# A change to a kernel

A Trainium2 kernel in raw Bass. Each change is traced through the code before it is run; then its result is given, and at the end why.

## The inputs

From the reference program:

~~~python
kernel_name = 'mk_gnn_resnorm_d2_gnn_r64_529e23'
_drawn_inputs = setup_inputs
def setup_inputs(seed: int=0):
    np.random.seed(seed)
    _w = jnp.asarray
    def _rec_inputs():
        import jax
        import jax.numpy as jnp
        _gk = jax.random.key(seed)
        x = -0.0005121 + 1.001 * jax.random.normal(jax.random.fold_in(_gk, 1), (100000, 32), jnp.float32)
        src = jax.random.randint(jax.random.fold_in(_gk, 2), (50000,), 0, 100000, jnp.int32)
        dst = jax.random.randint(jax.random.fold_in(_gk, 3), (50000,), 0, 100000, jnp.int32)
        _o = jnp.argsort(dst, stable=True)
        src = src[_o]
        dst = dst[_o]
        edge_attr_32 = -9.77346e-05 + 0.999888 * jax.random.normal(jax.random.fold_in(_gk, 12), (50000, 32), jnp.float32)
        edge_weight = jax.random.uniform(jax.random.fold_in(_gk, 13), (50000,), jnp.float32, 0.0, 1)
        return (x, src, dst, edge_attr_32, edge_weight)
    x, src, dst, edge_attr_32, edge_weight = _rec_inputs()
    def _L0_gnn_setup():
        import jax, jax.numpy as jnp
        import numpy as np
        N_NODES = 100000
        N_EDGES = 25000
        C = 32
        key = jax.random.key(seed)
        k1, k2, k3, k4 = jax.random.split(key, 4)
        signal = jax.random.normal(k1, (N_NODES, C), dtype=jnp.float32)
        weights = jax.random.uniform(k2, (N_EDGES,), dtype=jnp.float32)
        edge_src = jax.random.randint(k3, (N_EDGES,), 0, N_NODES)
        edge_dst = jax.random.randint(k4, (N_EDGES,), 0, N_NODES)
        return {'signal': signal, 'weights': weights, 'edge_src': edge_src, 'edge_dst': edge_dst, 'itr': 10}
    _L0_gnn_all = _L0_gnn_setup()
    _L0_gnn_in = {k: v for k, v in _L0_gnn_all.items() if k in ()}
    del _L0_gnn_all
    def _L1_gnn_setup():
        import jax, jax.numpy as jnp
        import numpy as np
        N_NODES = 100000
        N_EDGES = 25000
        IN_FEATS = 32
        OUT_FEATS = 32
        key = jax.random.key(seed)
        k1, k2, k3, k4, k5, k6 = jax.random.split(key, 6)
        feat = jax.random.normal(k1, (N_NODES, IN_FEATS), dtype=jnp.float32)
        edgeFeat = jax.random.normal(k2, (N_EDGES, IN_FEATS), dtype=jnp.float32)
        limit = float(np.sqrt(6.0 / (IN_FEATS + OUT_FEATS)))
        weight = jax.random.uniform(k3, (IN_FEATS, OUT_FEATS), dtype=jnp.float32, minval=-limit, maxval=limit)
        bias = jnp.zeros((OUT_FEATS,), dtype=jnp.float32)
        src = jax.random.randint(k4, (N_EDGES,), 0, N_NODES, dtype=jnp.int64)
        dst = jax.random.randint(k5, (N_EDGES,), 0, N_NODES, dtype=jnp.int64)
        return {'feat': feat, 'edgeFeat': edgeFeat, 'weight': weight, 'bias': bias, 'src': src, 'dst': dst}
    _L1_gnn_all = _L1_gnn_setup()
    _L1_gnn_in = {k: v for k, v in _L1_gnn_all.items() if k in ('weight', 'bias')}
    del _L1_gnn_all
    return {'x': x, 'src': src, 'dst': dst, 'edge_attr_32': edge_attr_32, 'edge_weight': edge_weight, 'L1_gnn_weight': _L1_gnn_in['weight'], 'L1_gnn_bias': _L1_gnn_in['bias']}
def setup_inputs(seed=0):
    import zlib
    import numpy as np
    out = dict(_drawn_inputs(seed))
    spreads = {'L1_gnn_bias': (0.0, 0.1)}
    factors = {}
    for name, (base, spread) in spreads.items():
        noise = np.random.default_rng([zlib.crc32(name.encode()), seed]).standard_normal(out[name].shape)
        drawn = base * np.exp(spread * noise) if base else spread * noise
        out[name] = jnp.asarray(drawn.astype(out[name].dtype))
    for name, factor in factors.items():
        out[name] = (out[name] * factor).astype(out[name].dtype)
    return out
~~~

## The kernel

This version passes the check below. Parts that the changes do not touch are left out, as marked.

~~~python
from contextlib import ExitStack
import concourse.bass as bass
from concourse import mybir
ALU = mybir.AluOpType
ACT = mybir.ActivationFunctionType
AX = mybir.AxisListType
F32 = mybir.dt.float32
I32 = mybir.dt.int32
U8 = mybir.dt.uint8
P = 128
EPS = 1e-5
ITERATIONS = 10
SIDE = 512
SORTED = P * SIDE
HALO = 16
GC = 28
RW = 68
# ... lines 18 to 26 left out
GD = 25
HIST = ITERATIONS - 1
BLOCK_COLS = 20
class Count:
    def __init__(self, sem, step=1):
        self.sem, self.step, self.n, self.loops = sem, step, 0, []
    def inc(self, instruction):
        self.n += 1
        return instruction.then_inc(self.sem, self.step)
    def value(self):
        v = self.n * self.step
        for i, per in self.loops:
            v = i * (per * self.step) + v
        return v
    def enter(self, i, per):
        self.loops.append((i, per))
        return self.n
    def leave(self, start, trips):
        _, per = self.loops.pop()
        assert self.n - start == per, (self.n - start, per)
        self.n = start + per * trips
FIRST_BITS = [j for k in range(1, 10) for j in reversed(range(k))]
SORT_NET = [("row", FIRST_BITS)]
# ... lines 50 to 52 left out
def backwards(net):
    return [(kind, list(reversed(bits))) for kind, bits in reversed(net)]
# ... lines 55 to 63 left out
def resnorm_gnn(nc, x, src, dst, edge_attr, edge_weight, weight, bias, out, debug=None):
    N, C = x.shape
    E = src.shape[0]
    LANES = -(-E // SIDE)
    ROWS = LANES * SIDE
    FULL, REST = E // SIDE, E % SIDE
    NC_ = 392
    NG = NC_ // GC
    assert P * NC_ == ROWS and ROWS <= SORTED and ROWS - E > 0 and T * P <= 65024 and C == 32
    AW = C + 1
    HC = CAPS[AR][0] + CAPS[BR][0]
    assert HC == P
    DROWS = 16
    BLOCK = P * DROWS
    NB = N // BLOCK
    TAILP = (N - NB * BLOCK) // DROWS
    BUFS = 4
    assert NB % BUFS == 0 and NB * BLOCK + TAILP * DROWS == N
    def scratch(name, shape, dt):
        kind = "ExternalOutput" if debug and name in debug else "Internal"
        return nc.dram_tensor(name, shape, dt, kind=kind).ap()
    rec_d = scratch("rec_d", [ROWS, RW], F32)
    dstp_d = scratch("dstp_d", [HALO + SORTED + HALO], I32)
    merged_d = scratch("merged_d", [HALO + 2 * SORTED + HALO], F32)
    joined_d = scratch("joined_d", [2 * SORTED], F32)
    srcs_d = scratch("srcs_d", [HALO + SORTED + HALO], F32)
    tab_d = [scratch(f"tab{k}_d", [P * HC, C], F32) for k in range(HIST)]
# ... lines 91 to 96 stand in the diff
        def psum(name, shape, dt):
            return ctx.enter_context(nc.psum_tensor(name, shape, dt))
        def sem(name):
            return ctx.enter_context(nc.semaphore(name))
        ARENA = 52000
        arena = sb("arena", [P, ARENA], F32)
        ident = sb("ident", [P, P], F32)
        small = sb("small", [P, 64], F32)
        small_i = sb("small_i", [P, 8], I32)
        wblk = sb("wblk", [P, P], F32)
        bias_b = sb("bias_b", [P, C], F32)
        flags = sb("flags", [1, 2], I32)
        e_idx = sb("e_idx", [P, SIDE], I32)
        def part(start, shape, dt=F32, tile=None):
            size = 1
            for n in shape:
# ... lines 113 to 116 left out
            if len(shape) == 2:
                v = v.rearrange("p (a b) -> p a b", a=shape[0])
            if len(shape) == 3:
                v = v.rearrange("p (a b c) -> p a b c", a=shape[0], b=shape[1])
            return v
        class Room:
            def __init__(self, at, end):
                self.at, self.end = at, end
            def take(self, shape, dt=F32):
                size = 1
                for n in shape:
                    size *= n
                start, self.at = self.at, self.at + size
                assert self.at <= self.end, (self.at, self.end)
                return part(start, shape, dt)
        early = Room(0, ARENA)
        masks_s = early.take([136 * (SIDE // 2) // 4]).bitcast(U8)
        masks_m = early.take([17 * SIDE // 4]).bitcast(U8)
        row_s = [early.take([SIDE]) for _ in range(2)]
        row_m = [early.take([2 * SIDE]) for _ in range(2)]
        col_t = [early.take([2 * SIDE]) for _ in range(2)]
        src_i = early.take([SIDE], I32)
# ... lines 139 to 144 stand in the diff
        counts = early.take([4 * DEGS, SIDE])
        before_counts = Room(early.at - 4 * DEGS * SIDE, early.at)
        wide_v = before_counts.take([2 * SIDE + 2 * HALO])
        wide_i = before_counts.take([2 * SIDE + 2 * HALO], I32)
        wide_tag = before_counts.take([2 * SIDE + 2 * HALO])
        node_v = before_counts.take([SIDE + 2 * HALO])
        node_i = before_counts.take([SIDE + 2 * HALO], I32)
        node_act = before_counts.take([SIDE + 2 * HALO])
# ... lines 153 to 157 left out
        dst_h = before_counts.take([SIDE + 2 * HALO], I32)
        is_read = early.take([SIDE])
        cls = early.take([SIDE])
        group = early.take([SIDE])
        group_first = early.take([SIDE])
        layer = early.take([SIDE])
        edge_at = early.take([SIDE])
        active = early.take([SIDE])
        real = early.take([SIDE])
        rank = early.take([SIDE])
        pos = early.take([SIDE])
        tmp = [early.take([SIDE]) for _ in range(3)]
        tmp_i = [early.take([SIDE], I32) for _ in range(3)]
        ones = early.take([SIDE])
        rec4 = early.take([SIDE, 4])
        totals = early.take([4 * DEGS])
        region_n = early.take([4 * DEGS])
        region_h = early.take([4 * DEGS])
        group_off = early.take([4 * DEGS])
        faults = early.take([32])
        upper = early.take([P])
        all_ones = early.take([P])
        sentinel = early.take([6, HALO])
# ... lines 181 to 186 stand in the diff
        f_un = later.take([max(CAPS[AU][0], CAPS[BU][0]), C])
        u_buf = later.take([COLS_OF[AR], C])
        hist_b = [later.take([BLOCK_COLS, HIST * C]) for _ in range(2)]
        stat = [later.take([max(CAPS[AU][0], CAPS[BU][0])]) for _ in range(3)]
        assert COLS_OF[BR] <= COLS_OF[AR]
        last = Room(0, ARENA)
        attr = last.take([DC, C])
        dst_w = last.take([DC + 1], I32)
        dst_f = last.take([DC + 1])
        src_w = last.take([DC], I32)
        goes = last.take([DC], I32)
# ... lines 198 to 200 left out
        got = [last.take([GD, AW]) for _ in range(2)]
        put = [last.take([GD, C]) for _ in range(2)]
# ... lines 203 to 205 left out
        runs = [last.take([C, GD + 1]) for _ in range(2)]
        def dense_tiles(start, h, shapes):
            size = sum(s[0] * (s[1] if len(s) > 1 else 1) for s in shapes.values())
            at, t = start + h * size, {}
            for name, shape in shapes.items():
                t[name] = part(at, shape)
                at += shape[0] * (shape[1] if len(shape) > 1 else 1)
            return t, at
        norm_shapes = {"y": [DROWS, C], "sq": [DROWS, C], "sum": [DROWS], "mean": [DROWS], "var": [DROWS],
# ... lines 215 to 217 left out
        for h in range(2):
            t, end1 = dense_tiles(HB_AT, h, {**norm_shapes, "o": [DROWS, AW]})
            d1.append(t)
        assert end1 <= HB_AT + 2 * BLOCK_COLS * HIST * C
        for h in range(BUFS):
            t, end2 = dense_tiles(last.at, h, {**norm_shapes, "x": [DROWS, AW], "agg": [DROWS, C], "f": [DROWS, C]})
# ... lines 224 to 246 left out
        s_hstored = [sem(f"hidden_rows_{h}_stored") for h in range(2)]
# ... lines 248 to 255 left out
        s_rec4d = sem("record_tails_stored")
        s_flags = sem("flags_written")
# ... lines 258 to 290 left out
        s_weights = sem("weights_loaded")
        s_sumin = [sem(f"sums_{h}_loaded") for h in range(BUFS)]
        s_x1in = [sem(f"layer0_rows_{h}_loaded") for h in range(BUFS)]
        s_biased = sem("bias_added")
        s_centred = sem("last_block_centred")
        s_squared = sem("last_block_squared")
        s_lvar = sem("last_block_variance_ready")
        s_lstd = sem("last_block_deviation_ready")
# ... lines 299 to 309 stand in the diff
        core_w = slice(HALO, HALO + 2 * SIDE)
        core_n = slice(HALO, HALO + SIDE)
        def linear(tensor, start, pitch, rows, width):
            return bass.AP(tensor.tensor, start, [[pitch, rows], [1, width]])
        def rec_cols(c0, c1, lo, hi):
            return rec[:, c0:c1, lo:hi]
        def rows_of_class(k, lo=0, hi=None):
# ... lines 317 to 335 left out
        def _(sp):
# ... lines 337 to 342 left out
            spilled = Count(s_spilled, 16)
            sp.wait_ge(s_clear, 1)
            sp.dma_start(src_i[0:FULL], src[0:FULL * SIDE].rearrange("(p c) -> p c", c=SIDE)).then_inc(s_src, 16)
            sp.dma_start(src_i[FULL:FULL + 1, 0:REST], src[FULL * SIDE:E].rearrange("(o c) -> o c", o=1)).then_inc(s_src, 16)
            FG, RG = E // NC_, E % NC_
            for a, ids in enumerate((dst, src)):
                sp.dma_start(gx[0:FG, a], ids[0:FG * NC_].rearrange("(p c) -> p c", c=NC_)).then_inc(s_gx, 16)
                sp.dma_start(gx[FG:FG + 1, a, 0:RG], ids[FG * NC_:E].rearrange("(o c) -> o c", o=1)).then_inc(s_gx, 16)
            sp.dma_start(dst_i[0:FULL], dst[0:FULL * SIDE].rearrange("(p c) -> p c", c=SIDE)).then_inc(s_dst, 16)
            sp.dma_start(dst_i[FULL:FULL + 1, 0:REST], dst[FULL * SIDE:E].rearrange("(o c) -> o c", o=1)).then_inc(s_dst, 16)
            sp.dma_start(root_w[0:FULL], edge_weight[0:FULL * SIDE].rearrange("(p c) -> p c", c=SIDE)).then_inc(s_wgt, 16)
            sp.dma_start(root_w[FULL:FULL + 1, 0:REST],
                         edge_weight[FULL * SIDE:E].rearrange("(o c) -> o c", o=1)).then_inc(s_wgt, 16)
# ... lines 356 to 359 left out
            ends(merged_d, sentinel[0:1, 0], sentinel[0:1, 1], 2 * SORTED)
            ends(srcs_d, sentinel[0:1, 1], sentinel[0:1, 2], SORTED)
            ends(dstp_d, sentinel_i[0:1, 0], sentinel_i[0:1, 1], SORTED)
            sp.wait_ge(s_dst, 32)
            sp.dma_start(dstp_d[HALO:HALO + SORTED].rearrange("(p c) -> p c", p=P), dst_i).then_inc(s_dstp, 16)
            sp.wait_ge(s_dstp, 16)
            sp.wait_ge(s_spilled, spilled.n * 16)
            sp.dma_start(dst_h, linear(dstp_d, 0, SIDE, P, NODE)).then_inc(s_dsth, 16)
            middle = merged_d[HALO:HALO + 2 * SORTED]
# ... lines 369 to 371 left out
            refill(wide_v, linear(merged_d, 0, 2 * SIDE, P, WIDE))
# ... lines 373 to 375 left out
            spill(3, srcs_d[HALO:HALO + SORTED].rearrange("(p c) -> p c", p=P), tmp[2])
            spilled.n += 1
            refill(node_v, linear(srcs_d, 0, SIDE, P, NODE))
            spill(4, middle.rearrange(by_lane, a=2, p=P), row_m[len(MERGE_NET[2][1]) % 2].rearrange("p (a c) -> p a c", a=2))
            spilled.n += 1
            refill(wide_b, linear(merged_d, 0, 2 * SIDE, P, WIDE))
            spill(5, joined_d.rearrange("(p c) -> p c", p=P), wide_a[:, core_w])
            spilled.n += 1
# ... lines 384 to 389 stand in the diff
                         zero_rows[0:80].rearrange("p a b -> p (a b)").unsqueeze(1)
                         .to_broadcast([80, pieces, 25 * C])).then_inc(s_aggd, 16)
            ahead = 0
            def publish(k, iteration):
                off = 0 if k == AR else CAPS[AR][0]
                n = CAPS[k][0]
                sp.wait_ge(s_ahead, ahead)
                sp.dma_start(tab_d[iteration].rearrange("(p c) f -> p c f", p=P)[:, off:off + n, :],
# ... lines 398 to 409 left out
            FD, RD = E // NC_, E % NC_
            sp.dma_start(attr[0:FD, NEAR:DC].rearrange("p c f -> p (c f)"),
                         edge_attr[0:FD * NC_].rearrange("(p c) f -> p (c f)", c=NC_)).then_inc(s_wide, 16)
            sp.dma_start(attr[FD:FD + 1, NEAR:NEAR + RD].rearrange("p c f -> p (c f)"),
                         edge_attr[FD * NC_:E].rearrange("(o c) f -> o (c f)", o=1)).then_inc(s_wide, 16)
            sp.dma_start(attr[1:P, 0:NEAR].rearrange("p c f -> p (c f)"),
                         bass.AP(edge_attr.tensor, (NC_ - NEAR) * C, [[NC_ * C, P - 1], [1, NEAR * C]])).then_inc(s_wide, 16)
            sp.dma_start(dst_w, linear(dstp_d, HALO - NEAR, NC_, P, DC + 1)).then_inc(s_wide, 16)
            sp.dma_start(src_w[0:FD, NEAR:DC], src[0:FD * NC_].rearrange("(p c) -> p c", c=NC_)).then_inc(s_wide, 16)
            sp.dma_start(src_w[FD:FD + 1, NEAR:NEAR + RD], src[FD * NC_:E].rearrange("(o c) -> o c", o=1)).then_inc(s_wide, 16)
            sp.dma_start(src_w[1:P, 0:NEAR], bass.AP(src.tensor, NC_ - NEAR, [[NC_, P - 1], [1, NEAR]])).then_inc(s_wide, 16)
            half = sp.value_load(flags[0:1, 1:2], min_val=0, max_val=1) * N
            def load_sums(h, np_, lo):
                sp.dma_start(d2[h]["agg"][0:np_].rearrange("p a b -> p (a b)"),
                             agg_d[bass.ds(half + lo, np_ * DROWS), :].rearrange("(p r) f -> p (r f)", r=DROWS)
# ... lines 425 to 434 left out
            with sp.Fori(1, NB // BUFS) as i:
# ... lines 436 to 447 left out
        def _(pool):
            nc.gpsimd.iota(place, [[1, SIDE]], base=0, channel_multiplier=SIDE,
# ... lines 450 to 454 left out
            nc.gpsimd.affine_select(out=ident[:], in_=ident[:], compare_op=ALU.not_equal, fill=1.0, base=0,
# ... lines 456 to 459 left out
            for g in range(NG):
                h = g % 2
                if g >= 2:
                    pool.wait_ge(s_hstored[h], (g // 2) * 16)
                for c in range(GC):
                    for a in range(2):
                        nc.gpsimd.indirect_dma_start(
# ... lines 467 to 472 stand in the diff
            pool.wait_ge(s_index, 1)
            def records(k, lo, hi):
                for c in range(COL0[k] + lo, COL0[k] + hi):
                    nc.gpsimd.indirect_dma_start(
                        rec[:, c, :], None, rec_d, bass.IndirectOffsetOnAxis(ap=e_idx[:, c:c + 1], axis=0),
                        bounds_check=ROWS - 1, oob_is_err=False).then_inc(s_rec[k], 16)
            def read_index(c):
                return bass.IndirectOffsetOnAxis(ap=rec[:, c, 65:66].bitcast(I32), axis=0)
            def round_of(it):
                for c in range(COL0[AR], COL0[AR] + COLS_OF[AR]):
                    nc.gpsimd.indirect_dma_start(rec[:, c, 0:C], None, tab_d[it], read_index(c),
                                                 bounds_check=P * HC - 1, oob_is_err=False).then_inc(s_round, 16)
            def history(b):
                h = b % 2
                pool.wait_ge(s_fill, b + 1)
                for col, n, at in block_layers(b):
                    for c in range(n):
                        nc.gpsimd.indirect_dma_start(hist_b[h][:, at + c, :], None, hist_d, read_index(col + c),
                                                     bounds_check=P * HC - 1, oob_is_err=False).then_inc(s_hgot[h], 16)
            def new_rows(k):
                for c in range(COL0[k], COL0[k] + CAPS[k][0]):
                    nc.gpsimd.indirect_dma_start(
                        x1_d[0:N], bass.IndirectOffsetOnAxis(ap=rec[:, c, 66:67].bitcast(I32), axis=0),
                        rec[:, c, C:2 * C + 1], None, bounds_check=N - 1, oob_is_err=False).then_inc(s_putd, 16)
# ... lines 497 to 526 left out
            pool.sem_inc(s_gone, 1)
            pool.wait_ge(s_didx, 1)
            pool.wait_ge(s_aggd, 16)
            def fetch(g):
# ... lines 531 to 533 left out
                for c in range(GD):
                    nc.gpsimd.indirect_dma_start(
                        got[h][:, c, :], None, x1_d[0:N],
                        bass.IndirectOffsetOnAxis(ap=src_w[:, g * GD + c:g * GD + c + 1], axis=0),
                        bounds_check=N - 1, oob_is_err=False).then_inc(s_got[h], 16)
            def deliver(g):
                h = g % 2
                pool.wait_ge(s_sums, g + 1)
                for c in range(GD):
                    nc.gpsimd.indirect_dma_start(
                        agg_d[0:N], bass.IndirectOffsetOnAxis(ap=goes[:, g * GD + c:g * GD + c + 1], axis=0),
                        put[h][:, c, :], None, bounds_check=N - 1, oob_is_err=False).then_inc(s_sumd[h], 16)
# ... lines 546 to 563 left out
        def _(act):
# ... lines 565 to 567 left out
            act.dma_start(bias_b[:], bias.rearrange("(o f) -> o f", o=1).to_broadcast([P, C])).then_inc(s_weights, 16)
            act.wait_ge(s_wgt, 32)
            nc.scalar.activation(root_w, root_w, ACT.Sqrt).then_inc(s_root, 1)
            for g in range(NG):
                h = g % 2
                act.wait_ge(s_hland[h], (g // 2 + 1) * 2 * GC * 16)
                act.dma_start(rec_d.rearrange("(p c) f -> p c f", p=P)[:, g * GC:(g + 1) * GC, 0:2 * C],
                              hidden[h]).then_inc(s_hstored[h], 16)
# ... lines 576 to 611 left out
            def fill_history(b):
# ... lines 613 to 615 left out
                for col, n, at in block_layers(b):
                    nc.scalar.activation(
                        hist_b[h][:, at:at + n, :].rearrange("p c (k f) -> p c k f", f=C),
                        rec[:, col:col + n, 0:C].unsqueeze(2).to_broadcast([P, n, HIST, C]), ACT.Copy).then_inc(s_copied, 1)
                    fills.n += 1
                act.wait_ge(s_copied, fills.n)
                act.sem_inc(s_fill, 1)
# ... lines 623 to 637 left out
            act.sem_inc(s_sumc, 2)
# ... lines 639 to 644 left out
            def square_and_root(hs, np_, base):
                for h in hs:
                    act.wait_ge(s_centred, base + (h + 1))
                    nc.scalar.activation(d2[h]["sq"][0:np_], d2[h]["y"][0:np_], ACT.Square).then_inc(s_squared, 1)
# ... lines 649 to 672 left out
        def _(pe):
# ... lines 674 to 714 left out
            pe.sem_inc(s_mm, BUFS)
# ... lines 716 to 724 left out
        def _(v):
            V = nc.vector
            done = Count(s_dve)
            def settle():
                v.sem_inc(s_settled, 1)
            def step(instruction):
                done.inc(instruction)
                v.wait_ge(s_dve, done.value())
# ... lines 733 to 746 left out
            v.sem_inc(s_clear, 1)
            v.sem_inc(s_mmfree, BUFS)
# ... lines 749 to 754 left out
            def halves(t, bit, width):
                return t[:, 0:width].rearrange("p (a h b) -> p a h b", h=2, b=1 << bit)
# ... lines 757 to 772 left out
            def turn(target, kind, width):
                v.sem_inc(s_toturn, 1)
# ... lines 775 to 790 left out
            def sort(masks=None):
                width, n, at = SIDE, 0, 0
# ... lines 793 to 830 left out
            def bounce():
                v.sem_inc(s_spill, 1)
                bounces.n += 1
                v.wait_ge(s_refill, bounces.value())
# ... lines 835 to 867 left out
            moved = row_s[len(SORT_NET[-1][1]) % 2]
# ... lines 869 to 903 left out
            v.sem_inc(s_ask, 1)
# ... lines 905 to 926 left out
            v.sem_inc(s_ask, 1)
# ... lines 928 to 931 left out
            v.sem_inc(s_flags, 1)
# ... lines 933 to 959 left out
            step(V.tensor_scalar(tmp[1], slots, 0.5, float(FAR), ALU.is_lt, ALU.mult))
            step(V.scalar_tensor_tensor(rec4[:, :, 1:2].bitcast(I32), slots.unsqueeze(2), -1.0, tmp[1].unsqueeze(2),
                                        ALU.add, ALU.add))
            v.wait_ge(s_root, 1)
            done.inc(V.tensor_copy(rec4[:, :, 0:1], root_w.unsqueeze(2)))
            done.inc(V.tensor_copy(rec4[:, :, 3:4].bitcast(I32), dst_i.unsqueeze(2)))
            step(V.tensor_scalar(tmp[1], src_i, 0.0, float(FAR), ALU.is_lt, ALU.mult))
            step(V.scalar_tensor_tensor(rec4[:, :, 2:3].bitcast(I32), src_i.unsqueeze(2), 0.0, tmp[1].unsqueeze(2),
                                        ALU.max, ALU.add))
            v.sem_inc(s_rec4, 1)
            tail = slice(96, P)
            step(V.tensor_scalar(tmp[0][tail], place[tail], -float(E), None, ALU.add))
            step(V.tensor_copy(tmp[1][tail], tmp[0][tail]))
            for r in range(NGR):
                step(V.tensor_scalar(tmp[2][tail], tmp[0][tail], region_h[tail, r:r + 1], region_n[tail, r:r + 1],
                                     ALU.is_ge, ALU.mult))
                step(V.tensor_tensor(tmp[1][tail], tmp[1][tail], tmp[2][tail], ALU.add))
            step(V.tensor_tensor(pos[tail], pos[tail], tmp[1][tail], ALU.subtract))
# ... lines 978 to 980 left out
            step(V.tensor_scalar(edge_at, edge_at, float(E), None, ALU.min))
            step(V.tensor_scalar(tmp[0], pos, 32512.0, None, ALU.is_lt))
# ... lines 983 to 987 left out
            step(V.tensor_copy(tmp_i[1], edge_at))
            step(V.tensor_scalar(tmp_i[0], tmp_i[0], 16, None, ALU.logical_shift_left))
            step(V.tensor_tensor(tmp_i[0], tmp_i[0], tmp_i[1], ALU.bitwise_or))
            step(V.tensor_scalar(tmp[0], tmp[0], -2.0, 1.0, ALU.mult, ALU.add))
            step(V.tensor_tensor(row_s[0], tmp_i[0].bitcast(F32), tmp[0], ALU.mult))
            sort()
            turn(col_t[0], "row", SIDE)
# ... lines 995 to 1000 stand in the diff
                v.wait_ge(s_hstored[h], NG // 2 * 16)
            step(V.memset(zero_rows, 0.0))
            v.sem_inc(s_zero, 1)
            for h in range(2):
                step(V.memset(d1[h]["o"][:, :, C:AW], 1.0))
            v.sem_inc(s_go1, 1)
            def weights_of(c0, n):
                return rec_cols(c0, c0 + n, 64, 65).to_broadcast([P, n, C])
            def iterate(k, lo, layers, ends_of):
                n0 = layers[0][1]
                own = rows_of_class(k, lo, lo + n0)
                for col, n, at in layers:
                    done.inc(V.tensor_tensor(u_buf[:, at:at + n, :], ends_of(col, n, at), own[:, 0:n, :], ALU.subtract))
                v.wait_ge(s_dve, done.value())
                for col, n, at in layers:
                    done.inc(V.scalar_tensor_tensor(u_buf[:, at:at + n, :], u_buf[:, at:at + n, :], 0.0,
                                                    weights_of(col, n), ALU.max, ALU.mult))
                v.wait_ge(s_dve, done.value())
# ... lines 1019 to 1037 left out
            def finish(k):
# ... lines 1039 to 1041 left out
                def bc(a, lo, hi):
                    return a[:, lo:hi].unsqueeze(2).to_broadcast([P, hi - lo, C])
# ... lines 1044 to 1058 left out
                v.sem_inc(s_lvar0, 1)
# ... lines 1060 to 1064 left out
                v.sem_inc(s_made, 1)
            def norm_steps(u, np_, target, n):
                def bc(a):
                    return a[0:np_].unsqueeze(2).to_broadcast([np_, DROWS, C])
                def centre():
# ... lines 1070 to 1072 left out
                    step(V.tensor_tensor(u["sq"][0:np_], u["y"][0:np_], u["y"][0:np_], ALU.mult))
                    step(V.tensor_reduce(u["var"][0:np_], u["sq"][0:np_], AX.X, ALU.add))
                    v.sem_inc(s_var, 1)
                def norm():
# ... lines 1077 to 1079 left out
                    v.sem_inc(s_res, 1)
# ... lines 1081 to 1096 left out
            v.sem_inc(s_ahead, 1)
            begin(BR)
            for it in range(ITERATIONS):
# ... lines 1100 to 1103 left out
                if it < HIST:
                    v.sem_inc(s_ahead, 1)
# ... lines 1106 to 1126 left out
            for it in range(1, ITERATIONS):
# ... lines 1128 to 1132 left out
                if it < HIST:
                    v.sem_inc(s_ahead, 1)
# ... lines 1135 to 1137 left out
            for b, (lo, hi) in enumerate(UN_BLOCKS):
# ... lines 1139 to 1149 left out
                v.sem_inc(s_hwant[h], 1)
# ... lines 1151 to 1158 left out
            v.sem_inc(s_cleared1, 1)
# ... lines 1160 to 1167 left out
            v.sem_inc(s_didx, 1)
            step(v.tensor_tensor_scan(in_deg, d_same[:, 0:DC], d_same[:, 0:DC], 0.0, ALU.mult, ALU.add))
            step(V.tensor_scalar(in_deg, in_deg, 1.0, None, ALU.add))
            v.sem_inc(s_dvar, 1)
            v.wait_ge(s_dstd, 1)
            step(V.reciprocal(in_deg, in_deg))
            for g in range(DC // GD):
                h = g % 2
                cols = slice(g * GD, (g + 1) * GD)
# ... lines 1177 to 1182 left out
                v.sem_inc(s_taken, 1)
# ... lines 1184 to 1189 left out
                v.sem_inc(s_sums, 1)
# ... lines 1191 to 1198 left out
            def blocks(i, np_, hs):
                def bc(a):
                    return a[0:np_].unsqueeze(2).to_broadcast([np_, DROWS, C])
# ... lines 1202 to 1210 left out
                v.sem_inc(s_mmfree, len(hs))
                ends = each(hs, lambda u, h: V.tensor_scalar(u["mean"][0:np_], u["sum"][0:np_], 1.0 / C, None,
                                                             ALU.mult), ends)
                for h in hs:
                    u = d2[h]
                    v.wait_ge(s_dve, ends[h])
                    V.tensor_tensor(u["y"][0:np_], u["y"][0:np_], bc(u["mean"]), ALU.subtract).then_inc(s_centred, 1)
                for h in hs:
                    u = d2[h]
                    v.wait_ge(s_squared, i * BUFS + (h + 1))
                    V.tensor_reduce(u["var"][0:np_], u["sq"][0:np_], AX.X, ALU.add).then_inc(s_lvar, 1)
# ... lines 1222 to 1225 left out
                for h in hs:
# ... lines 1227 to 1230 left out
                    V.tensor_tensor(u["f"][0:np_], u["y"][0:np_], bc(u["rstd"]), ALU.mult).then_inc(s_lres, 1)
# ... lines 1232 to 1241 left out
def kernel(**inputs):
# ... lines 1243 to 1252 left out
    shape = arrays["in_x_dram"].shape
# ... lines 1254 to 1257 left out
~~~

## The check

Each version is built for the chip and then run in the instruction-level simulator with its race detector on. The run must end, and the outputs must be finite and agree with the reference within bounds. A version can fail by a data race, a semaphore race, a deadlock, NaN or inf, wrong values, a read of memory that it has not written, or a refusal by the build. The simulator fills memory that was never written with NaN and refuses most reads of bytes that still belong to an earlier tile.

## Change 1, to the kernel above

~~~diff
--- before.py
+++ after.py
@@ -91,6 +91,13 @@
     hist_d = scratch("hist_d", [P * HC, HIST * C], F32)
     x1_d = scratch("x1_d", [2 * N, AW], F32)
     agg_d = scratch("agg_d", [2 * N, C], F32)
+    gkey_d = scratch("gkey_d", [2, 2 * SORTED], F32)
+    gedge_d = scratch("gedge_d", [2, SORTED], I32)
+    gpair_d = scratch("gpair_d", [P, 2 * SIDE], F32)
+    gswap_d = scratch("gswap_d", [P, 2 * SIDE], F32)
+    gval_d = scratch("gval_d", [2 * SORTED, C], F32)
+    glen_d = scratch("glen_d", [2 * SORTED], F32)
+    gtab_d = scratch("gtab_d", [N, C], F32)
     with ExitStack() as ctx:
         def sb(name, shape, dt):
             return ctx.enter_context(nc.sbuf_tensor(name, shape, dt))
@@ -139,6 +146,7 @@
         dst_i = early.take([SIDE], I32)
         root_w = early.take([SIDE])
         place = early.take([SIDE])
+        early_free = early.at
         wide_same = early.take([2 * SIDE + 2 * HALO + 1])
         wide_a = early.take([2 * SIDE + 2 * HALO])
         wide_b = early.take([2 * SIDE + 2 * HALO])
@@ -181,6 +189,31 @@
         sentinel_i = part(early.at - 2 * HALO, [2, HALO], I32)
         gx = early.take([2, NC_], I32)
         hidden = [early.take([GC, 2 * C]) for _ in range(2)]
+        GW = 128
+        ahead_of = Room(early_free, ARENA)
+        g_key = ahead_of.take([2, SIDE])
+        g_other = ahead_of.take([2, SIDE])
+        g_place = ahead_of.take([SIDE], I32)
+        g_bits = [ahead_of.take([SIDE], I32) for _ in range(2)]
+        g_tmp = [ahead_of.take([SIDE]) for _ in range(3)]
+        g_mask = ahead_of.take([SIDE // 4]).bitcast(U8)
+        g_src = ahead_of.take([SIDE], I32)
+        g_dst = ahead_of.take([SIDE], I32)
+        g_put = ahead_of.take([SIDE], I32)
+        g_edge = ahead_of.take([SIDE], I32)
+        g_w = ahead_of.take([SIDE])
+        g_len = ahead_of.take([SIDE])
+        g_keys = ahead_of.take([SIDE + 2])
+        g_val = ahead_of.take([SIDE, C])
+        g_rows = [ahead_of.take([GW, AW]) for _ in range(2)]
+        g_recs = g_val.rearrange("p a b -> p (a b)")[:, 0:GW * RW].rearrange("p (a b) -> p a b", b=RW)
+        GR = 50
+        GP = 125
+        GT = N // (GP * GR)
+        g_x = g_rows[0].rearrange("p a b -> p (a b)")[:, 0:GR * C].rearrange("p (a b) -> p a b", b=C)
+        g_t = g_rows[1].rearrange("p a b -> p (a b)")[:, 0:GR * C].rearrange("p (a b) -> p a b", b=C)
+        g_o = g_val.rearrange("p a b -> p (a b)")[:, 0:GR * AW].rearrange("p (a b) -> p a b", b=AW)
+        assert GT * GP * GR == N
         later = Room(0, ARENA)
         rec = later.take([T, RW])
         f_read = later.take([HC, C])
@@ -299,11 +332,19 @@
         s_lres = sem("last_block_result_ready")
         s_lresd = [sem(f"last_block_{h}_stored") for h in range(BUFS)]
         s_settled = sem("dve_wait_ended")
+        s_spgate = sem("sp_gate_passed")
         s_sumt = sem("sums_turned")
         s_sumc = sem("turned_sums_copied")
         s_mm = sem("products_ready")
         s_mmfree = sem("products_read")
         s_gate = sem("pool_gate_passed")
+        s_gstep = sem("general_step_done")
+        s_gask = sem("general_transfer_wanted")
+        s_gmoved = sem("general_transfer_landed")
+        s_gans = sem("general_transfer_done")
+        s_gwant = sem("general_rows_wanted")
+        s_gland = sem("general_rows_moved")
+        s_ghave = sem("general_rows_done")
         block = ctx.enter_context(nc.Block())
         WIDE = 2 * SIDE + 2 * HALO
         NODE = SIDE + 2 * HALO
@@ -384,6 +425,69 @@
             refill(row_m[0].rearrange("p (a c) -> p a c", a=2), joined_d.rearrange(by_lane, a=2, p=P))
             sp.wait_ge(s_rec4, 1)
             sp.dma_start(rec_d[:, 2 * C:RW].rearrange("(p c) f -> p c f", c=SIDE), rec4[0:LANES]).then_inc(s_rec4d, 16)
+            def request(*transfers):
+                sp.wait_ge(s_gask, 1)
+                sp.sem_clear(s_gask)
+                for target, source in transfers:
+                    sp.dma_start(target, source).then_inc(s_gmoved, 16)
+                    sp.wait_ge(s_gmoved, 16)
+                    sp.sem_clear(s_gmoved)
+                sp.sem_inc(s_gans, 1)
+            def side_keys(a, tile, shift=0, width=SIDE):
+                return (tile, bass.AP(gkey_d.tensor, a * 2 * SORTED + shift, [[SIDE, P], [1, width]]))
+            def sort_pairs(a):
+                for k in range(1, 17):
+                    for j in reversed(range(k)):
+                        if j >= 9:
+                            by_pair = "(a h b) c -> a h b c"
+                            there = gswap_d.rearrange(by_pair, h=2, b=1 << (j - 9))
+                            here = gpair_d.rearrange(by_pair, h=2, b=1 << (j - 9))
+                            request((gpair_d, g_key.rearrange("p a b -> p (a b)")),
+                                    (there[:, 0], here[:, 1]), (there[:, 1], here[:, 0]),
+                                    (g_other.rearrange("p a b -> p (a b)"), gswap_d))
+                request((gkey_d[a, 0:SORTED].rearrange("(p c) -> p c", p=P), g_key[:, 0]),
+                        (gedge_d[a].rearrange("(p c) -> p c", p=P), g_edge))
+            def join_runs(a):
+                for d in range(16):
+                    request((gval_d[0:SORTED].rearrange("(p c) f -> p c f", p=P), g_val),
+                            (glen_d[0:SORTED].rearrange("(p c) -> p c", p=P), g_len),
+                            side_keys(a, g_tmp[1], 1 << d),
+                            (g_tmp[2], linear(glen_d, 1 << d, SIDE, P, SIDE)))
+                    for q in range(SIDE // GW):
+                        request((g_rows[0].rearrange("p a b -> p (a b)")[:, 0:GW * C],
+                                 linear(gval_d, ((1 << d) + q * GW) * C, SIDE * C, P, GW * C)))
+            sp.wait_ge(s_rec4d, 16)
+            sp.wait_ge(s_flags, 1)
+            sp.sem_inc(s_spgate, 1)
+            general = sp.value_load(flags[0:1, 1:2], min_val=0, max_val=1)
+            with sp.If(general != 0):
+                upper_half = [gkey_d[a, SORTED:2 * SORTED].rearrange("(p c) -> p c", p=P) for a in range(2)]
+                request((upper_half[0], g_tmp[0]), (upper_half[1], g_tmp[0]),
+                        (gval_d[SORTED:2 * SORTED].rearrange("(p c) f -> p c f", p=P), g_val),
+                        (glen_d[SORTED:2 * SORTED].rearrange("(p c) -> p c", p=P), g_tmp[1]),
+                        (agg_d[N:2 * N].rearrange("(p c) f -> p (c f)", p=GP)[:, 0:N // GP * C // 2],
+                         g_val.rearrange("p a b -> p (a b)")[0:GP, 0:N // GP * C // 2]),
+                        (agg_d[N:2 * N].rearrange("(p c) f -> p (c f)", p=GP)[:, N // GP * C // 2:N // GP * C],
+                         g_val.rearrange("p a b -> p (a b)")[0:GP, 0:N // GP * C // 2]),
+                        (gtab_d.rearrange("(p c) f -> p (c f)", p=GP), x.rearrange("(p c) f -> p (c f)", p=GP)))
+                for a in range(2):
+                    sort_pairs(a)
+                request((g_edge, gedge_d[0].rearrange("(p c) -> p c", p=P)))
+                request((g_keys[:, 1:SIDE + 1], gkey_d[0, 0:SORTED].rearrange("(p c) -> p c", p=P)),
+                        (g_keys[1:P, 0:1], bass.AP(gkey_d.tensor, SIDE - 1, [[SIDE, P - 1], [1, 1]])))
+                with sp.Fori(0, ITERATIONS):
+                    join_runs(0)
+                with sp.Fori(0, GT) as i:
+                    request((g_x[0:GP].rearrange("p a b -> p (a b)"),
+                             x[bass.ds(i * (GP * GR), GP * GR), :].rearrange("(p r) f -> p (r f)", r=GR)),
+                            (g_t[0:GP].rearrange("p a b -> p (a b)"),
+                             gtab_d[bass.ds(i * (GP * GR), GP * GR), :].rearrange("(p r) f -> p (r f)", r=GR)))
+                    request((x1_d[bass.ds(i * (GP * GR) + N, GP * GR), :].rearrange("(p r) f -> p (r f)", r=GR),
+                             g_o[0:GP].rearrange("p a b -> p (a b)")))
+                request((g_edge, gedge_d[1].rearrange("(p c) -> p c", p=P)))
+                request((g_keys[:, 1:SIDE + 1], gkey_d[1, 0:SORTED].rearrange("(p c) -> p c", p=P)),
+                        (g_keys[1:P, 0:1], bass.AP(gkey_d.tensor, 2 * SORTED + SIDE - 1, [[SIDE, P - 1], [1, 1]])))
+                join_runs(1)
             sp.wait_ge(s_zero, 1)
             pieces = N // (80 * 25)
             sp.dma_start(agg_d[0:N].rearrange("(p k r) f -> p k (r f)", p=80, k=pieces),
@@ -467,6 +571,43 @@
                             hidden[h][:, c, a * C:(a + 1) * C], None, x,
                             bass.IndirectOffsetOnAxis(ap=gx[:, a, g * GC + c:g * GC + c + 1], axis=0)
                         ).then_inc(s_hland[h], 16)
+            def general_rows(*moves):
+                pool.wait_ge(s_gwant, 1)
+                pool.sem_clear(s_gwant)
+                for tile, number, table, n, is_store in moves:
+                    width = tile.shape[1]
+                    for c in range(width):
+                        at = bass.IndirectOffsetOnAxis(ap=number[:, c:c + 1], axis=0)
+                        if is_store:
+                            nc.gpsimd.indirect_dma_start(table, at, tile[:, c], None, bounds_check=n - 1,
+                                                         oob_is_err=False).then_inc(s_gland, 16)
+                        else:
+                            nc.gpsimd.indirect_dma_start(tile[:, c], None, table, at, bounds_check=n - 1,
+                                                         oob_is_err=False).then_inc(s_gland, 16)
+                    pool.wait_ge(s_gland, width * 16)
+                    pool.sem_clear(s_gland)
+                pool.sem_inc(s_ghave, 1)
+            pool.wait_ge(s_flags, 1)
+            pool.sem_inc(s_gate, 1)
+            general = pool.value_load(flags[0:1, 1:2], min_val=0, max_val=1)
+            with pool.If(general != 0):
+                quarters = [slice(q * GW, (q + 1) * GW) for q in range(SIDE // GW)]
+                for q in quarters:
+                    general_rows((g_recs, g_edge[:, q], rec_d, ROWS, False))
+                with pool.Fori(0, ITERATIONS):
+                    for q in quarters:
+                        general_rows((g_rows[0][:, :, 0:C], g_dst[:, q], gtab_d, N, False),
+                                     (g_rows[1][:, :, 0:C], g_src[:, q], gtab_d, N, False))
+                    for q in quarters:
+                        general_rows((g_rows[0][:, :, 0:C], g_src[:, q], gtab_d, N, False))
+                        general_rows((g_val[:, q], g_put[:, q], gtab_d, N, True))
+                general_rows((g_len.unsqueeze(2), g_put, x1_d.rearrange("n (f o) -> (n f) o", o=1), 2 * N * AW, True))
+                for q in quarters:
+                    general_rows((g_recs, g_edge[:, q], rec_d, ROWS, False))
+                for q in quarters:
+                    general_rows((g_rows[0], g_src[:, q], x1_d, 2 * N, False),
+                                 (g_rows[1][:, :, 0:C], g_edge[:, q], edge_attr, E, False))
+                general_rows((g_val, g_put, agg_d, 2 * N, True))
             pool.wait_ge(s_rec4d, 16)
             for h in range(2):
                 pool.wait_ge(s_hstored[h], NG // 2 * 16)
@@ -995,6 +1136,162 @@
             step(V.tensor_scalar(e_idx[:].rearrange("q (p b) -> q b p", b=4),
                                  col_t[0][:, 0:SIDE].bitcast(I32).rearrange("q (b p) -> q b p", b=4),
                                  0xFFFF, None, ALU.bitwise_and))
+            def gstep(instruction):
+                instruction.then_inc(s_gstep, 1)
+                v.wait_ge(s_gstep, 1)
+                v.sem_clear(s_gstep)
+            def transfer():
+                v.sem_inc(s_gask, 1)
+                v.wait_ge(s_gans, 1)
+                v.sem_clear(s_gans)
+            def move_rows():
+                v.sem_inc(s_gwant, 1)
+                v.wait_ge(s_ghave, 1)
+                v.sem_clear(s_ghave)
+            def sort_pairs():
+                gstep(V.tensor_copy(g_key[:, 1], place))
+                for k in range(1, 17):
+                    for j in reversed(range(k)):
+                        if j >= 9:
+                            transfer()
+                        else:
+                            for t in range(2):
+                                s, o = halves(g_key[:, t], j, SIDE), halves(g_other[:, t], j, SIDE)
+                                gstep(V.tensor_copy(o[:, :, 0, :], s[:, :, 1, :]))
+                                gstep(V.tensor_copy(o[:, :, 1, :], s[:, :, 0, :]))
+                        gstep(V.tensor_scalar(g_bits[0], g_place, j, None, ALU.logical_shift_right))
+                        gstep(V.tensor_scalar(g_bits[1], g_place, k, None, ALU.logical_shift_right))
+                        gstep(V.tensor_tensor(g_bits[0], g_bits[0], g_bits[1], ALU.bitwise_xor))
+                        gstep(V.tensor_scalar(g_bits[0], g_bits[0], 1, None, ALU.bitwise_and))
+                        gstep(V.tensor_copy(g_tmp[2], g_bits[0]))
+                        gstep(V.tensor_tensor(g_tmp[0], g_other[:, 0], g_key[:, 0], ALU.is_equal))
+                        gstep(V.tensor_tensor(g_tmp[1], g_other[:, 1], g_key[:, 1], ALU.is_lt))
+                        gstep(V.tensor_tensor(g_tmp[1], g_tmp[1], g_tmp[0], ALU.mult))
+                        gstep(V.tensor_tensor(g_tmp[0], g_other[:, 0], g_key[:, 0], ALU.is_lt))
+                        gstep(V.tensor_tensor(g_tmp[0], g_tmp[0], g_tmp[1], ALU.add))
+                        gstep(V.tensor_tensor(g_mask, g_tmp[0], g_tmp[2], ALU.not_equal))
+                        for t in range(2):
+                            gstep(V.copy_predicated(g_key[:, t], g_mask, g_other[:, t]))
+                gstep(V.tensor_scalar(g_key[:, 1], g_key[:, 1], float(ROWS - 1), None, ALU.min))
+                gstep(V.tensor_copy(g_edge, g_key[:, 1]))
+                transfer()
+            def join_runs(op):
+                gstep(V.memset(g_len, 1.0))
+                for d in range(16):
+                    transfer()
+                    gstep(V.tensor_tensor(g_tmp[0], g_keys[:, 1:SIDE + 1], g_tmp[1], ALU.is_equal))
+                    gstep(V.tensor_tensor(g_tmp[2], g_tmp[2], g_tmp[0], ALU.mult))
+                    gstep(V.tensor_tensor(g_len, g_len, g_tmp[2], ALU.add))
+                    for q in range(SIDE // GW):
+                        cols = slice(q * GW, (q + 1) * GW)
+                        transfer()
+                        near = g_rows[0].rearrange("p a b -> p (a b)")[:, 0:GW * C].rearrange("p (a b) -> p a b", b=C)
+                        gstep(V.tensor_tensor(near, near, g_tmp[0][:, cols].unsqueeze(2).to_broadcast([P, GW, C]),
+                                              ALU.mult))
+                        gstep(V.tensor_tensor(g_val[:, cols], g_val[:, cols], near, op))
+            def inverse_root(y, value, t0, t1):
+                gstep(V.tensor_scalar(y.bitcast(I32), value.bitcast(I32), 1, None, ALU.logical_shift_right))
+                gstep(V.tensor_scalar(y.bitcast(I32), y.bitcast(I32), -1.0, float(0x5f3759df), ALU.mult, ALU.add))
+                for _ in range(5):
+                    gstep(V.tensor_tensor(t0, y, y, ALU.mult))
+                    gstep(V.tensor_tensor(t0, t0, value, ALU.mult))
+                    gstep(V.tensor_scalar(t0, t0, -0.5, 1.5, ALU.mult, ALU.add))
+                    gstep(V.tensor_tensor(y, y, t0, ALU.mult))
+            def side_of(a):
+                transfer()
+                gstep(V.memset(g_keys[:, 0:1], -1.0))
+                transfer()
+                for q in range(SIDE // GW):
+                    cols = slice(q * GW, (q + 1) * GW)
+                    move_rows()
+                    gstep(V.tensor_copy(g_w[:, cols].unsqueeze(2), g_recs[:, :, 64:65]))
+                    gstep(V.tensor_scalar(g_src[:, cols].unsqueeze(2), g_recs[:, :, 66:67].bitcast(I32), float(N - 1), None,
+                                          ALU.min))
+                    gstep(V.tensor_scalar(g_dst[:, cols].unsqueeze(2), g_recs[:, :, 67:68].bitcast(I32), float(N - 1), None,
+                                          ALU.min))
+                gstep(V.tensor_tensor(g_tmp[0], g_keys[:, 1:SIDE + 1], g_keys[:, 0:SIDE], ALU.is_equal))
+                gstep(V.tensor_scalar(g_tmp[1], g_keys[:, 1:SIDE + 1], float(N), None, ALU.is_ge))
+                gstep(V.tensor_tensor(g_tmp[0], g_tmp[0], g_tmp[1], ALU.max))
+                gstep(V.tensor_scalar(g_tmp[0], g_tmp[0], float(1 << 23), None, ALU.mult))
+            def put_at(scale, offset):
+                gstep(V.tensor_scalar(g_tmp[1], g_keys[:, 1:SIDE + 1], scale, offset, ALU.mult, ALU.add))
+                gstep(V.tensor_tensor(g_put, g_tmp[1], g_tmp[0], ALU.max))
+            def narrow(tile):
+                return tile[:, :, 0:C]
+            v.wait_ge(s_rec4d, 16)
+            for h in range(2):
+                v.wait_ge(s_hstored[h], NG // 2 * 16)
+            settle()
+            general = v.value_load(flags[0:1, 1:2], min_val=0, max_val=1)
+            with v.If(general != 0):
+                quarters = [slice(q * GW, (q + 1) * GW) for q in range(SIDE // GW)]
+                gstep(V.memset(g_tmp[0], -9.0))
+                gstep(V.memset(g_tmp[1], 0.0))
+                gstep(V.memset(g_val, 0.0))
+                transfer()
+                gstep(V.tensor_copy(g_place, place))
+                gstep(V.tensor_scalar(g_tmp[0], src_i, 0.0, 131071.0, ALU.is_lt, ALU.mult))
+                gstep(V.tensor_tensor(g_key[:, 0], src_i, g_tmp[0], ALU.max))
+                sort_pairs()
+                gstep(V.tensor_copy(g_key[:, 0], dst_i))
+                sort_pairs()
+                side_of(0)
+                put_at(1.0, 0.0)
+                settle()
+                with v.Fori(0, ITERATIONS):
+                    for q in quarters:
+                        move_rows()
+                        gstep(V.tensor_tensor(narrow(g_rows[0]), narrow(g_rows[0]), narrow(g_rows[1]), ALU.subtract))
+                        gstep(V.scalar_tensor_tensor(g_val[:, q], narrow(g_rows[0]), 0.0,
+                                                     g_w[:, q].unsqueeze(2).to_broadcast([P, GW, C]), ALU.max, ALU.mult))
+                    join_runs(ALU.max)
+                    for q in quarters:
+                        move_rows()
+                        gstep(V.tensor_tensor(g_val[:, q], g_val[:, q], narrow(g_rows[0]), ALU.add))
+                        move_rows()
+                    settle()
+                gstep(V.tensor_scalar(g_tmp[0], g_put, float(1 << 23), float(1 << 23), ALU.is_ge, ALU.mult))
+                put_at(float(AW), float(N * AW + C))
+                settle()
+                with v.Fori(0, GT):
+                    transfer()
+                    y, sq, o = g_x[0:GP], g_t[0:GP], g_o[0:GP]
+                    sums = [g_w[0:GP, k * GR:(k + 1) * GR] for k in range(5)]
+                    def bc(a):
+                        return a.unsqueeze(2).to_broadcast([GP, GR, C])
+                    gstep(V.tensor_tensor(y, y, sq, ALU.add))
+                    gstep(V.tensor_reduce(sums[0], y, AX.X, ALU.add))
+                    gstep(V.tensor_scalar(sums[0], sums[0], 1.0 / C, None, ALU.mult))
+                    gstep(V.tensor_tensor(y, y, bc(sums[0]), ALU.subtract))
+                    gstep(V.tensor_tensor(sq, y, y, ALU.mult))
+                    gstep(V.tensor_reduce(sums[1], sq, AX.X, ALU.add))
+                    gstep(V.tensor_scalar(sums[1], sums[1], 1.0 / C, EPS, ALU.mult, ALU.add))
+                    inverse_root(sums[2], sums[1], sums[3], sums[4])
+                    gstep(V.memset(o[:, :, C:AW], 1.0))
+                    gstep(V.tensor_tensor(o[:, :, 0:C], y, bc(sums[2]), ALU.mult))
+                    transfer()
+                    settle()
+                gstep(V.tensor_copy(g_tmp[1], g_len))
+                inverse_root(g_len, g_tmp[1], g_tmp[0], g_tmp[2])
+                move_rows()
+                side_of(1)
+                put_at(1.0, float(N))
+                gstep(V.tensor_scalar(g_src, g_src, float(N), None, ALU.add))
+                gstep(V.tensor_scalar(g_edge, g_edge, float(E - 1), None, ALU.min))
+                for q in quarters:
+                    move_rows()
+                    gstep(V.tensor_tensor(g_rows[0][:, :, 0:C], g_rows[0][:, :, 0:C],
+                                          g_rows[0][:, :, C:AW].to_broadcast([P, GW, C]), ALU.mult))
+                    gstep(V.tensor_tensor(g_val[:, q], g_rows[0][:, :, 0:C], narrow(g_rows[1]), ALU.add))
+                join_runs(ALU.add)
+                gstep(V.tensor_copy(g_tmp[1], g_len))
+                inverse_root(g_len, g_tmp[1], g_tmp[0], g_tmp[2])
+                for q in quarters:
+                    gstep(V.tensor_tensor(g_val[:, q], g_val[:, q],
+                                          g_len[:, q].unsqueeze(2).to_broadcast([P, GW, C]), ALU.mult))
+                move_rows()
+                gstep(V.tensor_scalar(e_idx[:], place, float(ROWS - 1), None, ALU.min))
+                settle()
             v.sem_inc(s_index, 1)
             v.wait_ge(s_rec4d, 16)
             for h in range(2):
~~~

### Trace

1. The hunks in order.
- Scratch: seven DRAM tensors `gkey_d` to `gtab_d`.
- SBUF: `early_free` marks the arena offset after `place`, and Room `ahead_of` holds the `g_*` tiles up to `ARENA`.
- Semaphores: `s_spgate` and seven `s_g*`.
- SP: waits on `s_rec4d` and `s_flags`, a load of `flags[0:1, 1:2]`, and an `If` body of requests.
- Pool: a wait on `s_flags`, `sem_inc(s_gate, 1)`, the same load, and an `If` body of indirect transfers.
- Vector: helpers, waits on `s_rec4d` and `s_hstored`, `settle()`, a load and an `If` body, all before `v.sem_inc(s_index, 1)`.

2. Does `ahead_of` fit? Before `early_free`, in 4-byte words: masks_s 136*256/4 = 8704, masks_m 17*512/4 = 2176, row_s 1024, row_m 2048, col_t 2048, and src_i, dst_i, root_w and place 2048. That makes 18048, which leaves 33952.
The new tiles: g_key 1024, g_other 1024, g_place 512, g_bits 1024, g_tmp 1536, g_mask 128, six tiles of 512 = 3072, g_keys 514, g_val 16384, g_rows 2*128*33 = 8448. The sum is 33666 words, or 134664 bytes of 135808. It ends at 51714, 286 words (1144 bytes) short of 52000, so `assert self.at <= self.end` holds. The arena itself does not grow.

3. Views: `g_recs` needs 128*68 = 8704 of 16384 words. `g_x` needs 1600 of 4224, and `g_o` 50*33 = 1650. GT = 100000 // 6250 = 16, and 16*6250 = 100000, so the assert holds. These views start at partition 0.

4. Which way does the branch go on the drawn inputs? The passing code already computes `half = sp.value_load(flags[0:1, 1:2], ...) * N` and loads sums from `agg_d[half + lo]`. The printed code before the change zeroes only `agg_d[0:N]` and delivers into `agg_d[0:N]`. With flag 1 the old kernel would have read the unwritten rows N to 2N and met NaN. It passed, so the flag is 0 here, unless a left-out line fills those rows. The bodies are therefore built but skipped at run time.

5. Are the flag bytes ordered before each load? The vector engine writes them in left-out lines that end with `v.sem_inc(s_flags, 1)`. SP and Pool each wait on `s_flags` >= 1, then issue a `sem_inc`, then load. The vector engine is the writer; its `step` waits on `s_dve` after completion, though the exact flag write is not printed. Its load comes after `settle()`. No later write of flags is printed.

6. Can the new waits form a cycle? Pool finishes its gather loop first and then waits on `s_flags`. Next in the old code came its wait on `s_rec4d`, which needs SP, which needs `s_rec4`, which the vector engine raises after `s_flags`. The new Pool wait is thus implied by an old one. SP's wait on `s_rec4d` is for its own DMA, issued just above, and `s_flags` precedes `s_rec4`, already waited on.
The vector waits added ahead of `s_index`: `s_rec4d` comes from SP and does not need `s_index`. `s_hstored[h]` needs 7 stores per h (NG = 14, value 112), issued by Activation after Pool's gathers. Pool issues those before its wait on `s_index`. Activation first waits on `s_wgt` and runs the sqrt, which needs nothing from `s_index`. No cycle.

7. Does the skip leave semaphores unbalanced? All `s_gask`, `s_gans`, `s_gwant`, `s_ghave`, `s_gmoved`, `s_gland` and `s_gstep` operations sit inside the three bodies, and all three test the same word. With flag 0 none of them executes. Outside the bodies only `s_spgate`, `s_gate` and `s_settled` gain increments. No printed line waits on any of them; left-out lines might.

8. Do the helper bodies pair up if run? `sort_pairs` requests once for each j >= 9 (k = 10 gives j = 9; k = 16 gives j = 15 down to 9) and once at the end, on both sides. `join_runs` makes 1 + 4 requests for each of 16 d on both. `side_of` has two transfers against SP's `g_edge` and `g_keys` requests. Pool's iteration makes 4 row answers, then 8, and the vector engine asks 4, then 8. After the loop comes one for `g_len`, then 4, 4 and 1, equal to the asks. The pairing agrees.

9. Does the build accept the DMAs? The farthest `gval_d` read starts at (32768 + 384)*32 = 1060864, and 127*16384 + 4096 more ends at 3145728, under 4194304. The `gkey_d` read with a = 1 and shift 32768 ends at 131072 + 32768 + 65536 = 229376, under 262144.
The `gswap_d` split with b = 64 gives a = 1 and matching shapes. The zero fill takes 12800 words per partition on 125 partitions, within `g_val`. The `gtab_d` copy has rows of 25600 elements, 102400 bytes. The Trainium skill's DMA page on descriptors treats rows over 64 KiB as troublesome only where no divisor fits a descriptor; 25600 has many. Nothing is cast: `g_edge` and `gedge_d` are both I32. None of these transfers touches PSUM.

10. Are the vector operands legal? Shifts and XOR act on I32 tiles, the shifts with integer immediates, like the existing `logical_shift_left` by 16. `g_mask` is U8 of 512 elements, matching `g_key[:, t]`. `g_rows[0][:, :, C:AW].to_broadcast([P, GW, C])` has the form of `weights_of`. `inverse_root` bitcasts F32 slices of equal width. The two-input operations read SBUF tiles that all start at partition 0, so the differing-quadrant condition does not arise.
Pool's store table `x1_d.rearrange("n (f o) -> (n f) o", o=1)` takes a one-element column `[P, 1]`. Its bound 2*N*AW - 1 = 6599999 is under 2^23, so the float indices are exact.

11. Could the overlap with `rec4`, `hidden` and `gx` corrupt the usual path? The `g_*` tiles lie over them, but every write is inside the skipped bodies. `e_idx` keeps the value from the `bitwise_and` step, because its overwrite is also inside the body. The waits before `settle()` only add ordering for the later reuse of the arena.

12. Semaphore count: eight more, against the 256 on the core, of which some are reserved. The full list is partly left out, so the total cannot be formed. The visible names stay below the limit.

13. Weighing: the run-time effect with flag 0 is three flag loads, three branches and waits already implied. The riskiest new access is Pool's load of `flags`, closed by `pool.wait_ge(s_flags, 1)` followed by `pool.sem_inc(s_gate, 1)`. The remaining risk is a build refusal somewhere in the large unexecuted bodies, or an unseen waiter on `s_gate` or `s_settled`. The forecast is that the version passes.

Verdict before the run: it passes the check (chance of passing: 77 in 100).

### Result

The version was refused by the build.

~~~text
ValueError: Your last dimension for gkey_d ap.ap=[[512, 127]] isn't contiguous! This results in O(n) DMAs for 1 element each. Fix or silence with `dma_start(..., allow_slow_non_contiguous=True)` or `with nc.allow_non_contiguous_dma(reason=...)`, which add [1, 1] padding
  line 1552, in kernel: resnorm_gnn(nc, *args)
  line 376, in resnorm_gnn: @block.sync
  line 476, in _: request((g_keys[:, 1:SIDE + 1], gkey_d[0, 0:SORTED].rearrange("(p c) -> p c", p=P)),
  line 432, in request: sp.dma_start(target, source).then_inc(s_gmoved, 16)
~~~

## Trying a fix

The message rejects a `gkey_d` access pattern `[[512, 127]]` in the `request` that loads `g_keys`. Change 1 added its second pair: `bass.AP(gkey_d.tensor, SIDE - 1, [[SIDE, P - 1], [1, 1]])`, with SIDE = 512 and P - 1 = 127. The last dimension counts one element; the message's pattern shows it dropped, leaving 127 single elements 512 apart. The request for side 1 repeats the slip at offset `2 * SORTED + SIDE - 1`. A repair can put the key before each partition's first key into column 0 through contiguous runs. Partition p needs elements p*512 - 1 to p*512 + 511, so partitions 1 to 127 can each read one run of 513 into columns 0 to 512. Partition 0 has no predecessor: it loads 512 keys from column 1, keeping the vector engine's -1.0. Doing this in both requests preserves their count, so the vector engine's `transfer()` calls still match.

~~~diff
--- before.py
+++ after.py
@@ -474,6 +474,6 @@
                     sort_pairs(a)
                 request((g_edge, gedge_d[0].rearrange("(p c) -> p c", p=P)))
-                request((g_keys[:, 1:SIDE + 1], gkey_d[0, 0:SORTED].rearrange("(p c) -> p c", p=P)),
-                        (g_keys[1:P, 0:1], bass.AP(gkey_d.tensor, SIDE - 1, [[SIDE, P - 1], [1, 1]])))
+                request((g_keys[0:1, 1:SIDE + 1], gkey_d[0:1, 0:SIDE]),
+                        (g_keys[1:P, 0:SIDE + 1], bass.AP(gkey_d.tensor, SIDE - 1, [[SIDE, P - 1], [1, SIDE + 1]])))
                 with sp.Fori(0, ITERATIONS):
                     join_runs(0)
@@ -486,6 +486,7 @@
                              g_o[0:GP].rearrange("p a b -> p (a b)")))
                 request((g_edge, gedge_d[1].rearrange("(p c) -> p c", p=P)))
-                request((g_keys[:, 1:SIDE + 1], gkey_d[1, 0:SORTED].rearrange("(p c) -> p c", p=P)),
-                        (g_keys[1:P, 0:1], bass.AP(gkey_d.tensor, 2 * SORTED + SIDE - 1, [[SIDE, P - 1], [1, 1]])))
+                request((g_keys[0:1, 1:SIDE + 1], gkey_d[1:2, 0:SIDE]),
+                        (g_keys[1:P, 0:SIDE + 1],
+                         bass.AP(gkey_d.tensor, 2 * SORTED + SIDE - 1, [[SIDE, P - 1], [1, SIDE + 1]])))
                 join_runs(1)
             sp.wait_ge(s_zero, 1)
~~~

Every `g_keys` load now has a contiguous run of 512 or 513 elements, so the refusal should not recur at either request. The last run for side 0 ends at 511 + 126*512 + 513 = 65536 elements, exactly `SORTED`. No tile, semaphore or transfer count changes. The remaining risk is a second refusal in the bodies traced after this line, chiefly Pool's one-element scatter or a vector operand, or an unseen waiter on a gate semaphore. A pass is more likely than not. Chance of passing: 70 in 100.

The patched version passed the check.

The run confirms that the builder takes both rewritten `g_keys` requests and that the kernel still passes; the patched version was not run on a chip. The patch cures the fault and gives up nothing of the change: each column 0 outside partition 0 still gets the preceding key, with as many requests. By step 4 the flag is likely 0, so the loads were built but likely not executed, and their values stay untested. The two requests were not tested apart.

## Why change 1 failed

In raw Bass, the builder refuses a plain DMA whose DRAM side has a last dimension that, once size-1 dimensions are dropped, is not contiguous, unless the code allows it with `allow_slow_non_contiguous=True` or `nc.allow_non_contiguous_dma(reason=...)`. The rule comes from the message; the Trainium skill's page on DMA bandwidth and descriptors gives its ground, one descriptor per element. Before the change no printed line loaded such a column. The `If` gives no shelter, because its body is built whatever the flag holds.

On a chip. The build refuses this version, so no program exists and nothing reaches a chip.

The trace in hindsight. Step 9 asked whether the build accepts the DMAs but did not visit `(g_keys[1:P, 0:1], bass.AP(gkey_d.tensor, SIDE - 1, [[SIDE, P - 1], [1, 1]]))`. It checked bounds, dtypes and row lengths over 64 KiB, and none of these covers the step between single elements.

Step 8 met the same request as "`g_keys` requests" and counted it only for pairing. Step 13 named a refusal in those bodies as a remaining risk without going through their plain DMAs one by one. The arena total in step 2 (33666 words, 286 spare) and the bounds in step 9 hold on a recount. The patched version passed with its semaphores unchanged, in line with step 6. If the flag is 0, as step 4 infers, that run does not test the pairing of step 8, which rests on the count in the code alone.

To carry over. When a change adds plain DMAs, write out each access pattern and ask what its last dimension is once size-1 dimensions are dropped, above all on the DRAM side of a one-element column taken across partitions. Do this also for transfers inside a branch that the inputs never take, since the build checks them all the same.
